# A change to a kernel

A Trainium2 kernel in Tile for eight cores. Each change is traced through the code before it is run; then its result is given, and at the end why.

## The reference

~~~python
import numpy as np
import jax
import jax.numpy as jnp
def _softmax(x, axis=-1):
    return jax.nn.softmax(x, axis=axis)
def _gelu(x):
    return jax.nn.gelu(x, approximate=True)
def _silu(x):
    return jax.nn.silu(x)
def _sigmoid(x):
    return jax.nn.sigmoid(x)
def _layernorm(x, axis=-1, eps=1e-05):
    m = jnp.mean(x, axis=axis, keepdims=True)
    v = jnp.var(x, axis=axis, keepdims=True)
    return (x - m) / jnp.sqrt(v + eps)
def _scatter_add(tgt, idx, src, axis=0):
    return tgt.at[idx].add(src)
def _segment_sum(src, seg, n):
    return jax.ops.segment_sum(src, seg, n)
kernel_name = 'mk_flamingo_gated_d1_seqx_r8_ab13e3'
def setup_float32(seed: int=0):
    np.random.seed(seed)
    _w = jnp.asarray
    def _rec_inputs():
        import jax
        import jax.numpy as jnp
        _rk = jax.random.key(0)
        x = 0.0002417 + 0.9998 * jax.random.normal(jax.random.fold_in(_rk, 1), (16, 64, 128), jnp.float32)
        _lenS = 64 - jax.random.randint(jax.random.fold_in(_rk, 7), (16,), 0, max(1, 64 // 4) + 1, jnp.int32)
        _lenS2 = 64 - jax.random.randint(jax.random.fold_in(_rk, 8), (16,), 0, max(1, 64 // 4) + 1, jnp.int32)
        _ctx_1024P = jax.random.normal(jax.random.fold_in(_rk, 11), (16, 16, 128), jnp.float32)
        _ctx_1024c = jax.random.dirichlet(jax.random.fold_in(_rk, 511), 0.3 * jnp.ones((16,), jnp.float32), (16, 64))
        _ctx_1024t = jnp.einsum('bsk,bkd->bsd', _ctx_1024c, _ctx_1024P)
        _ctx_1024t = _ctx_1024t * jax.lax.rsqrt(jnp.mean(jnp.square(_ctx_1024t)) + 1e-12) * 0.953939
        ctx_1024 = 7.22013e-05 + 1.00017 * (_ctx_1024t + 0.3 * jax.random.normal(jax.random.fold_in(_rk, 611), (16, 64, 128), jnp.float32))
        _g = jax.random.normal(jax.random.fold_in(_rk, 9001), (2, 1), jnp.float32)
        _g = jnp.sign(_g) * jnp.maximum(jnp.abs(_g), 1.0) + (_g == 0) * 1.0
        g_xattn = _g[0]
        g_ffn = _g[1]
        return (x, ctx_1024, g_xattn, g_ffn)
    x, ctx_1024, g_xattn, g_ffn = _rec_inputs()
    def _L0_xattn_setup():
        import jax, jax.numpy as jnp
        import numpy as np
        D_MODEL = 128
        B, S = (4, 256)
        key = jax.random.key(0)
        ks = jax.random.split(key, 10)
        s = 1.0 / np.sqrt(D_MODEL)
        return {'k': jax.random.normal(ks[0], (B, S, D_MODEL), jnp.float32), 'v': jax.random.normal(ks[1], (B, S, D_MODEL), jnp.float32), 'q': jax.random.normal(ks[2], (B, S, D_MODEL), jnp.float32), 'Wk': jax.random.normal(ks[3], (D_MODEL, D_MODEL), jnp.float32) * s, 'Wv': jax.random.normal(ks[4], (D_MODEL, D_MODEL), jnp.float32) * s, 'bv': jnp.zeros((D_MODEL,), jnp.float32), 'Wq': jax.random.normal(ks[5], (D_MODEL, D_MODEL), jnp.float32) * s, 'bq': jnp.zeros((D_MODEL,), jnp.float32), 'Wo': jax.random.normal(ks[6], (D_MODEL, D_MODEL), jnp.float32) * s, 'bo': jnp.zeros((D_MODEL,), jnp.float32)}
    _L0_xattn_all = _L0_xattn_setup()
    _L0_xattn_in = {k: v for k, v in _L0_xattn_all.items() if k in ('Wk', 'Wv', 'bv', 'Wq', 'bq', 'Wo', 'bo')}
    del _L0_xattn_all
    def _L0_ffn_setup():
        import jax, jax.numpy as jnp
        import numpy as np
        NUM_EXPERTS = 8
        TOP_K = 2
        key = jax.random.key(0)
        ks = jax.random.split(key, 6)
        B, S, D, F = (2, 256, 128, 512)
        E = NUM_EXPERTS
        sd = 1.0 / np.sqrt(D)
        sf = 1.0 / np.sqrt(F)
        return {'x': jax.random.normal(ks[0], (B, S, D), dtype=jnp.float32), 'gate_w': jax.random.normal(ks[1], (E, D), dtype=jnp.float32) * sd, 'w1': jax.random.uniform(ks[2], (F, E, D), dtype=jnp.float32, minval=-sd, maxval=sd), 'b1': jax.random.uniform(ks[3], (E, F), dtype=jnp.float32, minval=-sd, maxval=sd), 'w2': jax.random.uniform(ks[4], (D, E, F), dtype=jnp.float32, minval=-sf, maxval=sf), 'b2': jax.random.uniform(ks[5], (E, D), dtype=jnp.float32, minval=-sf, maxval=sf)}
    _L0_ffn_all = _L0_ffn_setup()
    _L0_ffn_in = {k: v for k, v in _L0_ffn_all.items() if k in ('gate_w', 'w1', 'b1', 'w2', 'b2')}
    del _L0_ffn_all
    return {'x': x, 'ctx_1024': ctx_1024, 'g_xattn': g_xattn, 'g_ffn': g_ffn, 'L0_xattn_Wk': _L0_xattn_in['Wk'], 'L0_xattn_Wv': _L0_xattn_in['Wv'], 'L0_xattn_bv': _L0_xattn_in['bv'], 'L0_xattn_Wq': _L0_xattn_in['Wq'], 'L0_xattn_bq': _L0_xattn_in['bq'], 'L0_xattn_Wo': _L0_xattn_in['Wo'], 'L0_xattn_bo': _L0_xattn_in['bo'], 'L0_ffn_gate_w': _L0_ffn_in['gate_w'], 'L0_ffn_w1': _L0_ffn_in['w1'], 'L0_ffn_b1': _L0_ffn_in['b1'], 'L0_ffn_w2': _L0_ffn_in['w2'], 'L0_ffn_b2': _L0_ffn_in['b2']}
def reference_float32(x, ctx_1024, g_xattn, g_ffn, L0_xattn_Wk, L0_xattn_Wv, L0_xattn_bv, L0_xattn_Wq, L0_xattn_bq, L0_xattn_Wo, L0_xattn_bo, L0_ffn_gate_w, L0_ffn_w1, L0_ffn_b1, L0_ffn_w2, L0_ffn_b2):
    import jax
    import jax.numpy as jnp
    def _L0_xattn_ref(k, v, q, Wk, Wv, bv, Wq, bq, Wo, bo):
        import jax, jax.numpy as jnp
        import numpy as np
        D_MODEL = 128
        B, S = (4, 256)
        kp = jnp.einsum('bsd,ed->bse', k, Wk)
        vp = jnp.einsum('bsd,ed->bse', v, Wv) + bv
        qp = jnp.einsum('bsd,ed->bse', q, Wq) + bq
        scale = 1.0 / jnp.sqrt(jnp.float32(kp.shape[-1]))
        scores = jnp.einsum('bqd,bkd->bqk', qp, kp) * scale
        probs = jax.nn.softmax(scores, axis=-1)
        ctx = jnp.einsum('bqk,bkd->bqd', probs, vp)
        return jnp.einsum('bqd,ed->bqe', ctx, Wo) + bo
    def _L0_ffn_ref(x, gate_w, w1, b1, w2, b2):
        import jax, jax.numpy as jnp
        import numpy as np
        NUM_EXPERTS = 8
        TOP_K = 2
        logits = jnp.einsum('bsd,ed->bse', x, gate_w)
        probs = jax.nn.softmax(logits, axis=-1)
        topk_probs, topk_idx = jax.lax.top_k(probs, TOP_K)
        oh = jax.nn.one_hot(topk_idx, NUM_EXPERTS, dtype=x.dtype)
        h = jnp.einsum('bsd,fed,bske->bskf', x, w1, oh)
        h = h + jnp.take(b1, topk_idx, axis=0)
        h = jax.nn.gelu(h)
        y = jnp.einsum('bskf,def,bske->bskd', h, w2, oh)
        y = y + jnp.take(b2, topk_idx, axis=0)
        out = jnp.sum(y * topk_probs[..., None], axis=-2)
        return out
    x = x + jnp.tanh(g_xattn[0]) * _L0_xattn_ref(ctx_1024, ctx_1024, _layernorm(x, axis=-1), L0_xattn_Wk, L0_xattn_Wv, L0_xattn_bv, L0_xattn_Wq, L0_xattn_bq, L0_xattn_Wo, L0_xattn_bo)
    x = x + jnp.tanh(g_ffn[0]) * _L0_ffn_ref(_layernorm(x, axis=-1), L0_ffn_gate_w, L0_ffn_w1, L0_ffn_b1, L0_ffn_w2, L0_ffn_b2)
    return x
_drawn_inputs = setup_float32
def setup_float32(seed=0):
    import zlib
    import numpy as np
    out = dict(_drawn_inputs(seed))
    spreads = {'L0_xattn_bv': (0.0, 0.1), 'L0_xattn_bq': (0.0, 0.39), 'L0_xattn_bo': (0.0, 0.1)}
    factors = {'L0_ffn_b1': 7.97, 'L0_ffn_b2': 5.598}
    for name, (base, spread) in spreads.items():
        noise = np.random.default_rng([zlib.crc32(name.encode()), seed]).standard_normal(out[name].shape)
        drawn = base * np.exp(spread * noise) if base else spread * noise
        out[name] = jnp.asarray(drawn.astype(out[name].dtype))
    for name, factor in factors.items():
        out[name] = (out[name] * factor).astype(out[name].dtype)
    return out
def setup_inputs():
    return {k: jnp.asarray(v).astype(jnp.bfloat16) for k, v in setup_float32(0).items()}
def reference(**inputs):
    out = reference_float32(**{k: v.astype(jnp.float32) for k, v in inputs.items()})
    return jax.tree.map(lambda v: v.astype(jnp.bfloat16), out)
~~~

## The kernel

This version passes the check below.

~~~python
from concourse import mybir
AF = mybir.ActivationFunctionType
OP = mybir.AluOpType
ET = mybir.EngineType
F32 = mybir.dt.float32
BF = mybir.dt.bfloat16
I32 = mybir.dt.int32
AX = mybir.AxisListType
E, F, D, T, C = 8, 512, 128, 128, 4
EPS = 1e-5
EXPERTS = [0, 1, 4, 5, 2, 3, 6, 7]
ORDER = """
warm:T warm:T warm:T warm:T warm:T warm:T stats:V warm:T warm:T warm:T aggr:V warm:T warm:T v1:V
xcb:V r1:P bt_p:T0 cT_p:T1 xT_p:T2 bt:S warm:T cT:V nr1:P xT:S u_p:T3 tr11:T4 sd1:P tr12:T4 ub:V
g_p:T5 oc_p:T6 xcf:P tr10:T4 gk:S c_p:T3 oc:V tr13:T4 tr22:T7 cs:V s_p:T0 bvb:P m_p:T1 th0:S tr20:T7
ttr:V tr23:T7 mT:S tr21:T7 cp1:V br_p:T2 exp:S vo_p:T5 cp2:S gwT_p:T6 mx:V snd1:P pT_p:T3 sm:V vo:S
bi0:T0 xbc:V snd2:P bi1:T1 pT:S rs0:V tbl:S gwT:V rs:V pv_p:T4 bi4:T7 xc:V bi5:T5 bi2:T2 v2:V
xfT_p:T3 s1:V r2:P xfT:S th1:S l_p:T6 hr:P xn:V top:V hb:V xnT_p:T4 mk:V xnT:V tz:S up0:T0 den:V
up1:T1 rden:V ge0:S up4:T7 ex1:V up5:T5 er:V g0:V ge1:S bi3:T3 gt:V ge4:S gT_p:T4 dn0:T6 gT:V ge5:S
dn1:T0 up2:T2 b2g_p:T1 up3:T3 ge2:S x1:V bi6:T7 bi7:T4 fo0:V ge3:S dn4:T5 fo1:V up6:T7 dn5:T1 fo4:V
ge6:S dn2:T2 fo5:V up7:T4 dn3:T6 fo2:V gea:S dn6:T3 geb:S fo3:V dna:T0 fo6:V dnb:T0 fo7:V
"""
def input_shard_spec():
    s = ("core_a", "core_b", "hbm")
    return {
        "x": (s, None, None),
        "ctx_1024": (s, None, None),
        "L0_ffn_w1": (("core_b", "hbm"), "core_a", None),
        "L0_ffn_w2": (None, "core_a", ("core_b", "hbm")),
    }
def kernel(tc, ins, outs):
    nc = tc.nc
    V, S, P, PE = nc.vector, nc.scalar, nc.gpsimd, nc.tensor
    with (
        tc.sbuf_pool(name="sb", bufs=1) as sb,
        tc.psum_pool(name="ps", bufs=1) as pp,
        tc.manual_schedule(engines={ET.PE, ET.Activation, ET.DVE, ET.Pool, ET.SP}),
    ):
        names = {}
        def t(shape, dt, name):
            names[name] = sb.tile(shape, dt, name=name)
            return names[name]
        f1 = lambda name: t([128, 1], F32, name)
        banks = [pp.tile([128, 512], F32, name=f"bank{i}") for i in range(8)]
        ps = {}
        def psum(name, bank, shape, dt=F32):
            if name not in ps:
                a = banks[bank][:] if dt == F32 else banks[bank][:].bitcast(dt)
                n = 1
                for s in shape[1:]:
                    n *= s
                a = a[0 : shape[0], 0:n]
                if len(shape) == 3:
                    a = a.rearrange("p (a b) -> p a b", b=shape[2])
                ps[name] = a
            return ps[name]
        idb = t([128, 128], BF, "idb")
        idf = t([128, 128], F32, "idf")
        cen = t([128, D + 1], BF, "cen")
        ind = t([128, C, 128], BF, "ind")
        mhalf = f1("mhalf")
        dum = f1("dum")
        x = t([T, D], BF, "x")
        cx = t([T, D], BF, "cx")
        wk = t([D, D], BF, "wk")
        wq = t([D, D], BF, "wq")
        bq = t([D, 1], BF, "bq")
        wv = t([D, D], BF, "wv")
        wo = t([D, D], BF, "wo")
        w1s = t([128, 4, D], BF, "w1s")
        w2s = t([D, 4, 128], BF, "w2s")
        gw = t([128, D], BF, "gw")
        b1 = t([128, E, 128], BF, "b1")
        b2 = t([128, D], BF, "b2")
        bv = t([D, 2], BF, "bv")
        gx = t([128, 1], BF, "gx")
        gf = t([128, 1], BF, "gf")
        gt = t([T, 128], F32, "gt")
        wm = [[t([128, 2, 128], BF, f"wm{i}{j}") for j in range(2)] for i in range(2)]
        wa = [[t([128, 8, 2, 128], BF, f"wa{i}{j}") for j in range(2)] for i in range(2)]
        every = t([128, 8, D], BF, "every")
        st = t([T, 6], F32, "st")
        mv = t([T, 2], F32, "mv")
        v1, r1, nr1, sd1 = f1("v1"), f1("r1"), f1("nr1"), f1("sd1")
        xcb = t([T, D], BF, "xcb")
        xcf = t([T, D], F32, "xcf")
        cT = t([D, T], BF, "cT")
        xT = t([D, T], BF, "xT")
        bt = t([D, D], BF, "bt")
        ub = t([D, 64], BF, "ub")
        gk = t([D, T], BF, "gk")
        cs = t([T, 64], F32, "cs")
        ns = t([T, 64], F32, "ns")
        nm = f1("nm")
        pr = t([T, 64], BF, "pr")
        oc = t([D, D + 1], BF, "oc")
        mT = t([D, D + 1], BF, "mT")
        vo = t([64, 2, D + 1], BF, "vo")
        th0, th1 = f1("th0"), f1("th1")
        sm, rs0, rs = f1("sm"), f1("rs0"), f1("rs")
        pT = t([64, T], BF, "pT")
        bvb = t([D, 2, T], BF, "bvb")
        xbc = t([T, D], F32, "xbc")
        mx = f1("mx")
        xc = t([T, D], F32, "xc")
        s1 = f1("s1")
        xsq = t([T, D], F32, "xsq")
        v2, r2, hr = f1("v2"), f1("r2"), f1("hr")
        xn = t([T, D], BF, "xn")
        xnT = t([D, T], BF, "xnT")
        xfT = t([D, T], F32, "xfT")
        gwT = t([D, E], F32, "gwT")
        top = t([T, 8], F32, "top")
        hb = f1("hb")
        mk = t([T, E], F32, "mk")
        tz = t([T, E], F32, "tz")
        den = t([T, E], F32, "den")
        rden = t([T, E], F32, "rden")
        ex1 = t([T, E], F32, "ex1")
        es, er = f1("es"), f1("er")
        g0 = t([T, E], F32, "g0")
        gT = t([128, T], BF, "gT")
        act = [t([128, C, T], BF, f"act{e}") for e in range(E)]
        acc = [t([T, D], F32, f"acc{i}") for i in range(E)]
        yo = t([T, D], BF, "yo")
        SP = nc.sync
        col = lambda n: ins[n][:].unsqueeze(1)
        bc = lambda n: ins[n][:].unsqueeze(0).to_broadcast([128, 1])
        tok = lambda n: ins[n][:, :, :].rearrange("b s d -> (b s) d")
        V.memset(idf[:], 0.0)
        V.memset(dum[:], 0.0)
        V.memset(mhalf[:], -0.5)
        V.memset(cen[:, D : D + 1], 1.0 / D)
        P.affine_select(out=idf[:], in_=idf[:], compare_op=OP.not_equal, fill=1.0, base=0, pattern=[[-1, 128]], channel_multiplier=1)
        S.activation(dum[:], dum[:], AF.Exp)
        V.memset(b1[:], 0.0)
        V.tensor_copy(idb[:], idf[:])
        V.tensor_scalar(cen[:, 0:D], idf[:], -1.0 / D, None, OP.add)
        V.memset(gw[:], 0.0)
        V.memset(b2[:], 0.0)
        V.memset(gt[:], 0.0)
        V.tensor_copy(ind[:], idf[:, 0:C].unsqueeze(2).to_broadcast([128, C, 128]))
        SP.dma_start(out=x[:], in_=tok("x"))
        SP.dma_start(out=wk[:], in_=ins["L0_xattn_Wk"][:, :])
        SP.dma_start(out=wq[:], in_=ins["L0_xattn_Wq"][:, :])
        SP.dma_start(out=w1s[:], in_=ins["L0_ffn_w1"][:, :, :])
        SP.dma_start(out=wo[:], in_=ins["L0_xattn_Wo"][:, :])
        SP.dma_start(out=w2s[:], in_=ins["L0_ffn_w2"][:, :, :])
        SP.dma_start(out=wv[:], in_=ins["L0_xattn_Wv"][:, :])
        SP.dma_start(out=gx[:], in_=bc("g_xattn"))
        SP.dma_start(out=b1[0:C, :, :], in_=ins["L0_ffn_b1"][:, :].rearrange("e (c p) -> c e p", p=128))
        SP.dma_start(out=gw[0:E, :], in_=ins["L0_ffn_gate_w"][:, :])
        SP.dma_start(out=gf[:], in_=bc("g_ffn"))
        SP.dma_start(out=b2[0:E, :], in_=ins["L0_ffn_b2"][:, :])
        P.dma_start(out=cx[:], in_=tok("ctx_1024"))
        P.dma_start(out=bq[:], in_=col("L0_xattn_bq"))
        P.dma_start(out=bv[:, 0:1], in_=col("L0_xattn_bv"))
        P.dma_start(out=bv[:, 1:2], in_=col("L0_xattn_bo"))
        halves = [slice(0, 64), slice(64, 128)]
        mm = PE.matmul
        def copy(g, out, in_):
            (S.copy if g == "S" else V.tensor_copy)(out, in_)
        step = {}
        def do(f):
            step[f.__name__] = f
        def simple(name, f):
            step[name] = f
        if True:
            simple("stats", lambda g, k: V.bn_stats(st[:], x[:]))
            simple("aggr", lambda g, k: V.bn_aggr(mv[:], st[:]))
            simple("v1", lambda g, k: V.tensor_scalar(v1[:], mv[:, 1:2], EPS, None, OP.add))
            simple("xcb", lambda g, k: V.tensor_scalar(xcb[:], x[:], mv[:, 0:1], None, OP.subtract))
            simple("r1", lambda g, k: P.tensor_tensor(r1[:], v1[:], mhalf[:], OP.pow))
            simple("nr1", lambda g, k: P.tensor_scalar(nr1[:], r1[:], -1.0, 0.0, OP.mult, OP.add))
            simple("sd1", lambda g, k: P.tensor_scalar(sd1[:], v1[:], r1[:], 1.0, OP.mult, OP.mult))
            simple("xcf", lambda g, k: P.tensor_scalar(xcf[:], x[:], mv[:, 0:1], None, OP.subtract))
            simple("bt_p", lambda g, k: mm(psum("bt", k, [D, D]), wk[:], wq[:], start=True, stop=True))
            simple("bt", lambda g, k: S.activation(bt[:], ps["bt"], AF.Copy, scale=D**-0.5))
            simple("cT_p", lambda g, k: PE.transpose(psum("cT", k, [D, T], BF), cx[:], idb[:]))
            simple("cT", lambda g, k: copy(g, cT[:], ps["cT"]))
            simple("xT_p", lambda g, k: PE.transpose(psum("xT", k, [D, T], BF), xcb[:], idb[:]))
            simple("xT", lambda g, k: copy(g, xT[:], ps["xT"]))
            simple("u_p", lambda g, k: mm(psum("cu", k, [128, 72])[:, 64:65], wk[:], bq[:], start=True, stop=True))
            simple("ub", lambda g, k: V.tensor_scalar(ub[:], ps["cu"][:, 64:65].to_broadcast([D, 64]), D**-0.5, None, OP.mult))
            simple("g_p", lambda g, k: mm(psum("g", k, [D, T]), bt[:], cT[:], start=True, stop=True))
            simple("gk", lambda g, k: copy(g, gk[:], ps["g"]))
            simple("c_p", lambda g, k: [mm(ps["cu"][q, 0:64], ub[:], cT[:, q], start=True, stop=True) for q in halves])
            simple("cs", lambda g, k: V.tensor_scalar(cs[:], ps["cu"][:, 0:64], sd1[:], None, OP.mult))
            simple("s_p", lambda g, k: [mm(psum("s", k, [T, 64])[q, :], xT[:, q], gk[:, q], start=True, stop=True) for q in halves])
            simple("ttr", lambda g, k: V.tensor_tensor_reduce(out=ns[:], in0=ps["s"], in1=cs[:], scale=nr1[:], scalar=3.0e38, op0=OP.add, op1=OP.min, accum_out=nm[:]))
            simple("exp", lambda g, k: S.activation(pr[:], ns[:], AF.Exp, scale=-1.0, bias=nm[:]))
            simple("tbl", lambda g, k: S.preload_act_table(AF.Gelu_apprx_tanh))
            simple("sm", lambda g, k: V.tensor_reduce(sm[:], pr[:], AX.X, OP.add))
            simple("th0", lambda g, k: S.activation(th0[:], gx[:], AF.Tanh))
            simple("rs0", lambda g, k: V.reciprocal(rs0[:], sm[:]))
            simple("rs", lambda g, k: V.tensor_scalar(rs[:], rs0[:], th0[:], None, OP.mult))
            simple("pT_p", lambda g, k: PE.transpose(psum("pT", k, [64, T], BF), pr[:], idb[:]))
            simple("pT", lambda g, k: copy(g, pT[:], ps["pT"]))
            simple("oc_p", lambda g, k: mm(psum("oc", k, [D, D + 1]), wo[:], cen[:], start=True, stop=True))
            simple("oc", lambda g, k: copy(g, oc[:], ps["oc"]))
            simple("m_p", lambda g, k: mm(psum("m", k, [D, D + 1]), wv[:], oc[:], start=True, stop=True))
            simple("mT", lambda g, k: copy(g, mT[:], ps["m"]))
            simple("vo_p", lambda g, k: [mm(psum("vo", k, [64, 2, D + 1])[:, b, :], cT[:, halves[b]], mT[:], start=True, stop=True) for b in range(2)])
            simple("vo", lambda g, k: copy(g, vo[:], ps["vo"]))
            simple("bvb", lambda g, k: P.tensor_copy(bvb[:], bv[:].unsqueeze(2).to_broadcast([D, 2, T])))
            def br_p(g, k):
                mm(psum("br", k, [T, D + 1]), bvb[:, 0, :], oc[:], start=True, stop=False)
                mm(ps["br"], bvb[:, 1, :], cen[:], start=False, stop=True)
            do(br_p)
            simple("xbc", lambda g, k: V.scalar_tensor_tensor(xbc[:], ps["br"][:, 0:D], th0[:], xcf[:], OP.mult, OP.add))
            simple("mx", lambda g, k: V.tensor_scalar(mx[:], ps["br"][:, D : D + 1], th0[:], mv[:, 0:1], OP.mult, OP.add))
            simple("pv_p", lambda g, k: [mm(psum("pv", k, [T, D + 1])[halves[b], :], pT[:, halves[b]], vo[:, b, :], start=True, stop=True) for b in range(2)])
            simple("xc", lambda g, k: V.scalar_tensor_tensor(xc[:], ps["pv"][:, 0:D], rs[:], xbc[:], OP.mult, OP.add))
            simple("s1", lambda g, k: V.tensor_scalar(s1[:], ps["pv"][:, D : D + 1], rs[:], mx[:], OP.mult, OP.add))
            simple("v2", lambda g, k: V.tensor_tensor_reduce(out=xsq[:], in0=xc[:], in1=xc[:], scale=1.0 / D, scalar=EPS, op0=OP.mult, op1=OP.add, accum_out=v2[:]))
            simple("r2", lambda g, k: P.tensor_tensor(r2[:], v2[:], mhalf[:], OP.pow))
            simple("hr", lambda g, k: P.tensor_scalar(hr[:], r2[:], 0.5, 0.0, OP.mult, OP.add))
            simple("xn", lambda g, k: V.tensor_scalar(xn[:], xc[:], r2[:], None, OP.mult))
            simple("xnT_p", lambda g, k: PE.transpose(psum("xnT", k, [D, T], BF), xn[:], idb[:]))
            simple("xnT", lambda g, k: copy(g, xnT[:], ps["xnT"]))
            simple("xfT_p", lambda g, k: PE.transpose(psum("xfT", k, [D, T]), xc[:], idf[:]))
            simple("xfT", lambda g, k: copy(g, xfT[:], ps["xfT"]))
            simple("gwT_p", lambda g, k: PE.transpose(psum("gwT", k, [D, 128], BF), gw[:], idb[:]))
            simple("gwT", lambda g, k: V.tensor_copy(gwT[:], ps["gwT"][:, 0:E]))
            simple("l_p", lambda g, k: mm(psum("l", k, [T, E]), xfT[:], gwT[:], start=True, stop=True))
            simple("top", lambda g, k: V.max(top[:], ps["l"]))
            simple("hb", lambda g, k: V.tensor_scalar(hb[:], top[:, 0:1], r2[:], -0.5, OP.mult, OP.mult))
            simple("mk", lambda g, k: V.tensor_scalar(mk[:], ps["l"], top[:, 1:2], None, OP.is_ge))
            simple("tz", lambda g, k: S.activation(tz[:], ps["l"], AF.Tanh, scale=hr[:], bias=hb[:]))
            simple("th1", lambda g, k: S.activation(th1[:], gf[:], AF.Tanh))
            simple("den", lambda g, k: V.tensor_scalar(den[:], tz[:], -1.0, 1.0, OP.mult, OP.add))
            simple("rden", lambda g, k: V.reciprocal(rden[:], den[:]))
            simple("ex1", lambda g, k: V.tensor_scalar(ex1[:], rden[:], 2.0, -8.0, OP.mult, OP.add, accum_out=es[:]))
            simple("er", lambda g, k: V.reciprocal(er[:], es[:]))
            simple("g0", lambda g, k: V.scalar_tensor_tensor(g0[:], ex1[:], -1.0, mk[:], OP.add, OP.mult))
            simple("gt", lambda g, k: V.tensor_scalar(gt[:, 0:E], g0[:], er[:], th1[:], OP.mult, OP.mult))
            simple("gT_p", lambda g, k: PE.transpose(psum("gT", k, [128, T]), gt[:], idf[:]))
            simple("gT", lambda g, k: copy(g, gT[:], ps["gT"]))
            simple("b2g_p", lambda g, k: mm(psum("b2g", k, [T, D]), gT[:], b2[:], start=True, stop=True))
            simple("x1", lambda g, k: V.scalar_tensor_tensor(acc[0][:], ps["b2g"], s1[:], xc[:], OP.add, OP.add))
            simple("warm", lambda g, k: mm(banks[7][:, 0:128], idb[:], idb[:], start=True, stop=True))
        for p, w in ((1, w1s), (2, w2s)):
            for c in range(4):
                simple(f"tr{p}{c}", lambda g, k, p=p, w=w, c=c: PE.transpose(psum(f"tp{p}", k, [128, 4, 128], BF)[:, c, :], w[:, c, :], idb[:]))
            def cp(g, k, p=p):
                for j in range(2):
                    d = wm[p - 1][j][:].rearrange("p c d -> p (c d)")
                    s = ps[f"tp{p}"][:, 2 * j : 2 * j + 2, :].rearrange("p c d -> p (c d)")
                    if g == "S":
                        S.copy(d.bitcast(I32), s.bitcast(I32))
                    else:
                        V.tensor_copy(d, s)
            simple(f"cp{p}", cp)
        def own(e, c):
            return 4 * (e // 4) + c, (e % 4) // 2, e % 2
        def up(g, k, e):
            for c in range(C):
                r, j, i = own(e, c)
                mm(ps[f"h{e}"][:, c, :], wa[0][j][:, r, i, :], xnT[:], start=False, stop=True, skip_group_check=True)
        def down(g, k, e, cs):
            y = psum(f"y{e}", k, [T, D])
            for c in cs:
                r, j, i = own(e, c)
                mm(y, act[e][:, c, :], wa[1][j][:, r, i, :], start=(c == 0), stop=(c == C - 1))
        def gelu(e, cs):
            S.activation(act[e][:, cs, :], ps[f"h{e}"][:, cs, :], AF.Gelu_apprx_tanh)
        for n, e in enumerate(EXPERTS):
            simple(f"bi{e}", lambda g, k, e=e: mm(psum(f"h{e}", k, [128, C, T]), b1[:, e, :], ind[:], start=True, stop=False, skip_group_check=True))
            simple(f"up{e}", lambda g, k, e=e: up(g, k, e))
            simple(f"ge{e}", lambda g, k, e=e: gelu(e, slice(0, C)))
            simple(f"dn{e}", lambda g, k, e=e: down(g, k, e, range(C)))
            nxt = yo if n == E - 1 else acc[n + 1]
            simple(f"fo{e}", lambda g, k, e=e, n=n, nxt=nxt: V.scalar_tensor_tensor(nxt[:], ps[f"y{e}"], gt[:, e : e + 1], acc[n][:], OP.mult, OP.add))
        last = EXPERTS[-1]
        simple("gea", lambda g, k: gelu(last, slice(0, 2)))
        simple("geb", lambda g, k: gelu(last, slice(2, 4)))
        simple("dna", lambda g, k: down(g, k, last, (0, 1)))
        simple("dnb", lambda g, k: down(g, k, last, (2, 3)))
        allw = [wa[0][0], wa[1][0], wa[0][1], wa[1][1]]
        with tc.collective(replica_groups=[list(range(8))], shared_outs=[w[:] for w in allw] + [every[:]], sems=5) as cc:
            def send(i, j, n):
                cc.remote_dma_broadcast_einops(
                    wa[i][j][:].rearrange("p r i f -> p r (i f)"),
                    wm[i][j][:].rearrange("p i f -> p (i f)"),
                    remote_sem=cc.sems[n],
                    repeat="R p f -> S p R f",
                )
                cc.wait_inc(cc.sems[n], 16, acquire=[wa[i][j][:]])
            def snd1(g, k):
                send(0, 0, 0)
            def snd2(g, k):
                send(1, 0, 1)
                send(0, 1, 2)
                send(1, 1, 3)
            do(snd1)
            do(snd2)
            for tok_ in ORDER.split():
                name, where = tok_.split(":")
                step[name](where[0], int(where[1:]) if where[1:] else None)
            cc.remote_dma_broadcast_einops(every[:], yo[:], remote_sem=cc.sems[4], repeat="R p f -> S p R f")
            cc.wait_inc(cc.sems[4], 16, acquire=[every[:]])
        nc.sync.dma_start(out=outs[0][:, :, :].rearrange("(r b) s d -> (b s) r d", r=8), in_=every[:])
~~~

## The check

Each version is built for the chip and then run in the instruction-level simulator with its race detector on. The run must end, and the outputs must be finite and agree with the reference within bounds. A version can fail by a data race, a semaphore race, a deadlock, NaN or inf, wrong values, a read of memory that it has not written, or a refusal by the build. The simulator fills memory that was never written with NaN and refuses most reads of bytes that still belong to an earlier tile. Tile gives a tile its slot at its first write; tiles of one tag take their slots in the order in which the code first writes them, while other ready work may be reordered; a deadlock over slots is found when the kernel is built.

## Change 1, to the kernel above

~~~diff
--- before.py
+++ after.py
@@ -10,15 +10,15 @@
 EPS = 1e-5
 EXPERTS = [0, 1, 4, 5, 2, 3, 6, 7]
 ORDER = """
-warm:T warm:T warm:T warm:T warm:T warm:T stats:V warm:T warm:T warm:T aggr:V warm:T warm:T v1:V
-xcb:V r1:P bt_p:T0 cT_p:T1 xT_p:T2 bt:S warm:T cT:V nr1:P xT:S u_p:T3 tr11:T4 sd1:P tr12:T4 ub:V
-g_p:T5 oc_p:T6 xcf:P tr10:T4 gk:S c_p:T3 oc:V tr13:T4 tr22:T7 cs:V s_p:T0 bvb:P m_p:T1 th0:S tr20:T7
-ttr:V tr23:T7 mT:S tr21:T7 cp1:V br_p:T2 exp:S vo_p:T5 cp2:S gwT_p:T6 mx:V snd1:P pT_p:T3 sm:V vo:S
-bi0:T0 xbc:V snd2:P bi1:T1 pT:S rs0:V tbl:S gwT:V rs:V pv_p:T4 bi4:T7 xc:V bi5:T5 bi2:T2 v2:V
-xfT_p:T3 s1:V r2:P xfT:S th1:S l_p:T6 hr:P xn:V top:V hb:V xnT_p:T4 mk:V xnT:V tz:S up0:T0 den:V
-up1:T1 rden:V ge0:S up4:T7 ex1:V up5:T5 er:V g0:V ge1:S bi3:T3 gt:V ge4:S gT_p:T4 dn0:T6 gT:V ge5:S
-dn1:T0 up2:T2 b2g_p:T1 up3:T3 ge2:S x1:V bi6:T7 bi7:T4 fo0:V ge3:S dn4:T5 fo1:V up6:T7 dn5:T1 fo4:V
-ge6:S dn2:T2 fo5:V up7:T4 dn3:T6 fo2:V gea:S dn6:T3 geb:S fo3:V dna:T0 fo6:V dnb:T0 fo7:V
+stats:V aggr:V v1:V xcb:V bt_p:T0 r1:P cT_p:T1 xT_p:T2 bt:S cT:V xT:S nr1:P u_p:T3 tr11:T4 tr12:T4
+sd1:P ub:V g_p:T5 oc_p:T6 xcf:P tr10:T4 gk:S c_p:T3 oc:V tr13:T4 cs:V s_p:T7 bvb:P cp1:S m_p:T0
+ttr:V tr20:T1 th0:S br_p:T2 snd1:P mT:S tr23:T1 exp:S tr21:T1 xbc:V vo_p:T5 sm:V pT_p:T6 tr22:T1
+rs0:V vo:S pT:V bi0a:T3 rs:V th1:S gwT_p:T4 cp2:S mx:V pv_p:T7 tbl:S gwT:V snd2:P bi0b:T3 xc:V
+bi1a:T0 v2:V xfT_p:T6 s1:V bi1b:T0 r2:P bi4a:T5 xfT:S bi4b:T5 hr:P l_p:T2 xn:V bi5a:T1 bi5b:T1 top:V
+xnT_p:T4 bi2a:T7 hb:V bi2b:T7 xnT:S mk:V bi3a:T6 bi3b:T6 tz:S up0:T3 up1:T0 den:V ge0:S up4:T5
+rden:V up5:T1 ex1:V bi6a:T4 ge1:S er:V bi7a:T2 g0:V up2:T7 gt:V up3:T6 ge4:S bi6b:T4 gT_p:T3 dn0:T0
+ge5:S gT:V dn1:T5 fo0:V bi7b:T2 ge2:S b2g_p:T3 up6:T4 x1:V dn4:T1 ge3:S fo1:V dn5:T0 fo4:V dn2:T7
+ge6:S fo5:V dn3:T3 fo2:V up7:T2 fo3:V dn6:T5 gea:S comb:V geb:S dna:T6 fo6:V dnb:T6 fo7:V
 """
 def input_shard_spec():
     s = ("core_a", "core_b", "hbm")
@@ -121,7 +121,7 @@
         g0 = t([T, E], F32, "g0")
         gT = t([128, T], BF, "gT")
         act = [t([128, C, T], BF, f"act{e}") for e in range(E)]
-        acc = [t([T, D], F32, f"acc{i}") for i in range(E)]
+        acc = {n: t([T, D], F32, f"acc_{n}") for n in ("x1", 0, 1, 2, 3, 4, 5, 6, "comb")}
         yo = t([T, D], BF, "yo")
         SP = nc.sync
         col = lambda n: ins[n][:].unsqueeze(1)
@@ -237,7 +237,7 @@
             simple("gT_p", lambda g, k: PE.transpose(psum("gT", k, [128, T]), gt[:], idf[:]))
             simple("gT", lambda g, k: copy(g, gT[:], ps["gT"]))
             simple("b2g_p", lambda g, k: mm(psum("b2g", k, [T, D]), gT[:], b2[:], start=True, stop=True))
-            simple("x1", lambda g, k: V.scalar_tensor_tensor(acc[0][:], ps["b2g"], s1[:], xc[:], OP.add, OP.add))
+            simple("x1", lambda g, k: V.tensor_scalar(acc["x1"][:], ps["b2g"], s1[:], None, OP.add))
             simple("warm", lambda g, k: mm(banks[7][:, 0:128], idb[:], idb[:], start=True, stop=True))
         for p, w in ((1, w1s), (2, w2s)):
             for c in range(4):
@@ -264,13 +264,16 @@
                 mm(y, act[e][:, c, :], wa[1][j][:, r, i, :], start=(c == 0), stop=(c == C - 1))
         def gelu(e, cs):
             S.activation(act[e][:, cs, :], ps[f"h{e}"][:, cs, :], AF.Gelu_apprx_tanh)
+        base = {0: xc, 4: acc[0], 2: acc[4], 1: acc["x1"], 5: acc[1], 3: acc[5], 6: acc["comb"], 7: acc[6]}
+        simple("comb", lambda g, k: V.tensor_tensor(acc["comb"][:], acc[2][:], acc[3][:], OP.add))
         for n, e in enumerate(EXPERTS):
-            simple(f"bi{e}", lambda g, k, e=e: mm(psum(f"h{e}", k, [128, C, T]), b1[:, e, :], ind[:], start=True, stop=False, skip_group_check=True))
+            for p, cc_ in (("a", slice(0, 2)), ("b", slice(2, 4))):
+                simple(f"bi{e}{p}", lambda g, k, e=e, c2=cc_: mm(psum(f"h{e}", k, [128, C, T])[:, c2, :], b1[:, e, :], ind[:, c2, :], start=(c2.start == 0), stop=False, skip_group_check=True))
             simple(f"up{e}", lambda g, k, e=e: up(g, k, e))
             simple(f"ge{e}", lambda g, k, e=e: gelu(e, slice(0, C)))
             simple(f"dn{e}", lambda g, k, e=e: down(g, k, e, range(C)))
-            nxt = yo if n == E - 1 else acc[n + 1]
-            simple(f"fo{e}", lambda g, k, e=e, n=n, nxt=nxt: V.scalar_tensor_tensor(nxt[:], ps[f"y{e}"], gt[:, e : e + 1], acc[n][:], OP.mult, OP.add))
+            dst = yo if n == E - 1 else acc[e]
+            simple(f"fo{e}", lambda g, k, e=e, dst=dst: V.scalar_tensor_tensor(dst[:], ps[f"y{e}"], gt[:, e : e + 1], base[e][:], OP.mult, OP.add))
         last = EXPERTS[-1]
         simple("gea", lambda g, k: gelu(last, slice(0, 2)))
         simple("geb", lambda g, k: gelu(last, slice(2, 4)))
~~~

### Trace

1. The hunks, in order.
 - `ORDER`: every `warm` is gone. Steps are re-ordered, banks reassigned, `cp1` moves from V to S, `pT` to V, `xnT` stays on S, each `bi{e}` becomes `bi{e}a`/`bi{e}b`, and `comb:V` is new.
 - `acc`: a list of 8 tiles becomes a dict of 9 tiles with keys x1, 0 to 6, comb, each [128,128] F32, which is 512 bytes more per partition.
 - `x1`: now a `tensor_scalar` into `acc["x1"]`, without `xc`.
 - The `base` dict and `comb` step are added. `bi` is split over column halves 0:256 and 256:512 with `start` only on the first. `fo{e}` reads `base[e]` and writes `acc[e]`, or `yo` for the last.

2. Names. Could a token lack a step, or a step be used before its `ps` entry? `step` gets `bi0a` to `bi7b` from `simple(f"bi{e}{p}", ...)`, with `e` and `c2` bound as defaults. `up` reads `ps[f"h{e}"]`, created by `bi{e}a`, which precedes `up{e}` for all eight. `c_p` reads `ps["cu"]` after `u_p`. The inner loop reuses `p`, but the `tr` and `cp` closures bound theirs as defaults. Counting tokens against steps, every computing step of the old list is present, `dn7`/`ge7` being replaced by `dna`, `dnb`, `gea`, `geb` as before.

3. First part of the list, producers before consumers. `stats, aggr, v1, xcb`; `r1:P` after `v1`; `xT_p` after `xcb`; `ub` after `u_p`; `g_p` after `bt` and `cT`; `c_p` after `ub`; `sd1` precedes `cs`; `s_p` follows `xT` and `gk`; `ttr` follows `cs`, `s_p`, `nr1`. `m_p` follows `oc`; `br_p` follows `bvb` and `oc`; `xbc` follows `th0`, `br_p`, `xcf`; `vo_p` follows `mT`; `pT_p` follows `exp`. `pv_p` follows `pT` and `vo`. Nothing reads an unwritten tile here.

4. Second part. `xc` follows `rs`, `xbc`; `s1` follows `mx`, `rs`; `r2` follows `v2`; `l_p` follows `xfT` and `gwT`; `tz` follows `hr` and `hb`; `xnT_p` follows `xn`; `up0` follows `xnT`. `g0` follows `mk` and `ex1`; `gt` follows `er` and `th1`; `gT_p` follows `gt`; `fo0` follows `gt` and `dn0`. `b2g_p` follows `gT`, and `x1` follows `b2g_p`. All edges point backward in one list, so per-engine in-order queues give no cycle.

5. Banks 0 to 3, each reuse against the last reader of the old content.
 - Bank 0: bt (read by `bt:S`), m (`mT`), h1 (`ge1`), y0 (`fo0`), y5. `dn0:T0` is after `ge1:S`; `dn5:T0` is after `fo0:V`.
 - Bank 1: cT, tp2 (`cp2`), h5 (`ge5`), y4. `bi5a` is after `cp2`; `dn4` is after `ge5`.
 - Bank 2: xT, br (`xbc`, `mx`), l (`top`, `mk`, `tz`), h7. `l_p` is after `mx`; `bi7a` is after `tz`.
 - Bank 3: cu (`ub`, `cs`), h0 (`ge0`), gT (`gT`), b2g (`x1`), y3. `gT_p` is after `ge0`; `b2g_p` is after `gT:V`; `dn3` is after `x1`.

6. Banks 4 to 7.
 - Bank 4: tp1 (`cp1`), gwT (`gwT:V`), xnT (`xnT:S`), h6 (`ge6`). `bi6a` is after `xnT:S`.
 - Bank 5: g (`gk`), vo (`vo:S`), h4 (`ge4`), y1 (`fo1`), y6. `dn1` is after `ge4`; `dn6` is after `fo1`.
 - Bank 6: oc, pT, xfT, h3 (`ge3`), y7. `bi3a` is after `xfT:S`; `dna` is after `ge3`.
 - Bank 7: s (`ttr`), pv (`xc`, `s1`), h2 (`ge2`), y2. `bi2a` is after `s1`; `dn2` is after `ge2`.
 Every overwrite is issued after the last reader in program order, so the framework records it as a dependency and generates the semaphore. `mk` on V and `tz` on S share bank 2; same-bank access by two engines is serialised by the bank tracker. No loss of content and no collision.

7. The split bias matmul. Does `bi{e}b` with `start=False` add onto stale data? The Trainium skill's PSUM page states that a first matmul clears the written bits of the whole 2 KiB bank over its quadrants, and that a later one overwrites where the bit is clear. `bi0a` writes 128 partitions, so it clears the bits of all 512 columns and sets columns 0:256. `bi0b` then finds columns 256:512 clear, overwrites, and sets them. `up0` accumulates at c = 0..3 with all bits set.
 The claim for `bi{e}b` fails only if something else writes the bank between a and b. Between `bi0a:T3` and `bi0b:T3`: banks 4 and 7. Between `bi6a:T4` and `bi6b:T4`: 2, 7, 6. Between `bi7a:T2` and `bi7b:T2`: 7, 6, 4, 3, 0, 5. Between `bi2a:T7` and `bi2b:T7`: none. The other pairs either adjoin or have one different bank between (6 for `bi1`). TensorE matmuls complete in program order by the same pages. `up7:T2` comes after `bi7b`. Shapes: out [128,2,128], moving `ind[:, c2, :]` [128,2,128], 256 columns inside one bank. The suspicion closes.

8. Accumulator chains. By hand: `fo0` gives acc[0] = xc + g0·y0; `fo4` gives acc[4] from acc[0]; `fo2` gives acc[2] from acc[4]. `x1` gives b2g + s1; `fo1` gives acc[1]; `fo5` gives acc[5] from acc[1]; `fo3` gives acc[3] from acc[5]. The V order is `fo0, x1, fo1, fo4, fo5, fo2, fo3, comb, fo6, fo7`: each base is written first. `comb` = acc[2] + acc[3], `fo6` uses it, and `fo7` writes `yo` from acc[6]. The total is xc + s1 + b2g plus all eight experts, each once, the same as the old single chain. `xc` moved from `x1` to `fo0`, so it is counted once.

9. Operand legality. `x1`: one PSUM tensor and a [128,1] scalar `s1`. `fo*`: one PSUM tensor, one SBUF tensor. `comb`: two SBUF F32 tensors, both starting at partition 0. Pool steps touch only SBUF. All are within the one-PSUM-input rule.

10. `cp1` on S. The branch `S.copy(d.bitcast(I32), s.bitcast(I32))` now carries w1: [128,256] BF becomes [128,128] I32. Would the FP32-internal engine round the integer words? The ScalarE page calls its compute FP32 and says nothing more of a same-dtype I32 copy. The same branch already carries w2 through `cp2:S` in the version that passes; if rounding struck, the low bf16 of each pair would lose most of its mantissa there also. This is strong evidence, not proof, and stays a small residue.

11. Sends. `snd1:P` follows `cp1` and sends `wm00`; `snd2` follows `cp2` and sends the other three. `up0` (j = 0) and `up2` (j = 1) follow their acquires. Semaphores 0 to 4 and counts of 16 are untouched. Pool then runs `r2` and `hr`, after `snd2`; all cores run the same list, and each send precedes its wait, with no dependency on a later Pool step. No cycle.

12. Activation tables. `tbl` now comes after `th1`; only `tz` uses Tanh after the Gelu preload, which the old list also did. Removal of `warm` removes only a scratch write to bank 7 that no step reads.

13. Weighing. No fault was found. The riskiest new access is `bi{e}b` with `start=False`, closed by `start=(c2.start == 0)` on the same bank with no foreign write between. The residue is the I32 copy of w1. The forecast is a pass.

Verdict before the run: it passes the check (chance of passing: 92 in 100).

### Result

The version passed the check.

## Why change 1 passed

A near version gave wrong values:

~~~text
AssertionError: relative error 3.907140e-02 > 2e-2
assert 0.03907140062510598 < 0.02
~~~

From that version to this one:

~~~diff
--- before.py
+++ after.py
@@ -269,5 +269,5 @@
         for n, e in enumerate(EXPERTS):
             for p, cc_ in (("a", slice(0, 2)), ("b", slice(2, 4))):
-                simple(f"bi{e}{p}", lambda g, k, e=e, c2=cc_: mm(psum(f"h{e}", k, [128, C, T])[:, c2, :], b1[:, e, :], ind[:, c2, :], start=True, stop=False, skip_group_check=True))
+                simple(f"bi{e}{p}", lambda g, k, e=e, c2=cc_: mm(psum(f"h{e}", k, [128, C, T])[:, c2, :], b1[:, e, :], ind[:, c2, :], start=(c2.start == 0), stop=False, skip_group_check=True))
             simple(f"up{e}", lambda g, k, e=e: up(g, k, e))
             simple(f"ge{e}", lambda g, k, e=e: gelu(e, slice(0, C)))
~~~

The place most likely to break is the bias matmul now cut in two. `bi{e}a` covers columns 0:256 and `bi{e}b` columns 256:512 of one PSUM bank, and `up` then adds with `start=False` in all four column blocks.

The deciding rule is in the Trainium skill's PSUM page. A matmul that starts a group clears the written bits, not the data, over the whole 2 KiB bank on the quadrants it writes; one without the flag adds where the bit is set and overwrites where it is clear.

`start=(c2.start == 0)` makes only `a` clear the bank. `b` finds columns 256:512 clear, overwrites and sets them, so every later `up` adds to the bias. In the order list no other step writes that bank between `a`, `b` and `up`.

The near version differs only in `start=True` on both halves. There `b` clears the bits of columns 0:256 too, so `up` overwrites the bias of c = 0 and 1 in every expert. `b1` is scaled by 7.97 in the setup, so the loss is finite but visible: `relative error 3.907140e-02 > 2e-2`. The kernel before the change avoided this with one full-width `bi{e}`, a single clearing matmul per bank.

The trace in hindsight. The forecast was right. Step 7 decided it: it gave the clearing rule and checked the matmuls between each pair; step 13 named the `start` expression that the near version lacks.

Step 1 is false in "`xnT` stays on S": the old list has `xnT:V` and the new one `xnT:S`, so it moves from V to S. Step 6 still places the next writer of that bank, `bi6a`, after `xnT:S`, so nothing follows from the slip.

The bank lists of steps 5 and 6 and the accumulator chain of step 8 recount correctly.

Step 10 inferred from `cp2:S` that the `S.copy` of `I32` words is safe for w1, and left it open. The pass settles it for the simulator; on a chip it was not run.

To carry over. When one full-bank matmul that opens an accumulation is split into column pieces of the same bank, all issued before the matmuls that accumulate onto them, check that no piece after the first issued carries `start=True`, and that no other matmul starts a group in that bank on the same quadrants before the accumulating matmuls finish.
